# A change to a kernel

A Trainium2 kernel in raw Bass. Each change is traced through the code before it is run; then its result is given, and at the end why.

## The inputs

From the reference program:

~~~python
kernel_name = 'mk_perceiver_d2_seqx_r4_526a19'
~~~

The reference program's inputs, by name, type and shape:

~~~text
x: float32 [16, 64, 256]
ctx_1024: float32 [16, 256, 256]
fside_BxSxS2_0: float32 [16, 64, 256]
mask_BxSxS2_ik1: int32 [16, 64, 256]
L0_xattn_wq_k: float32 [256, 256]
L0_xattn_wq_b: float32 [256]
L0_xattn_wk_k: float32 [256, 256]
L0_xattn_wk_b: float32 [256]
L0_xattn_wv_k: float32 [256, 256]
L0_xattn_wv_b: float32 [256]
L0_xattn_wo_k: float32 [256, 256]
L0_xattn_wo_b: float32 [256]
L0_attn_Wq: float32 [256, 256]
L0_attn_bq: float32 [256]
L0_attn_Wk: float32 [256, 256]
L0_attn_bk: float32 [256]
L0_attn_Wv: float32 [256, 256]
L0_attn_bv: float32 [256]
L0_attn_Wr: float32 [256, 512]
L0_attn_br: float32 [512]
L0_attn_Wo: float32 [256, 256]
L0_attn_bo: float32 [256]
L0_ffn_gate_w: float32 [8, 256]
L0_ffn_gate_b: float32 [8]
L0_ffn_expert_w: float32 [8, 256, 256]
L0_ffn_expert_b: float32 [8, 256]
L1_xattn_W_q: float32 [256, 256]
L1_xattn_b_q: float32 [256]
L1_xattn_W_k: float32 [256, 256]
L1_xattn_b_k: float32 [256]
L1_xattn_W_v: float32 [256, 256]
L1_xattn_b_v: float32 [256]
L1_xattn_W_o: float32 [256, 256]
L1_xattn_b_o: float32 [256]
L1_attn_a_params: float32 [128]
L1_attn_B_w: float32 [256, 256]
L1_attn_C_w: float32 [256, 256]
L1_attn_D: float32 [256]
L1_ffn_norm1_w: float32 [256]
L1_ffn_Wq: float32 [256, 256]
L1_ffn_Wk: float32 [256, 64]
L1_ffn_Wv: float32 [256, 64]
L1_ffn_Wo: float32 [256, 256]
L1_ffn_norm2_w: float32 [256]
L1_ffn_router_w: float32 [256, 8]
L1_ffn_router_b: float32 [8]
L1_ffn_W1: float32 [8, 256, 1024]
L1_ffn_b1: float32 [8, 1024]
L1_ffn_W2: float32 [8, 256, 1024]
L1_ffn_b2: float32 [8, 1024]
L1_ffn_W3: float32 [8, 1024, 256]
L1_ffn_b3: float32 [8, 256]
~~~

## The kernel

This version passes the check below. Parts that the changes do not touch are left out, as marked.

~~~python
from contextlib import ExitStack
import numpy as np
import concourse.bass as bass
from concourse import mybir
F32 = mybir.dt.float32
F16 = mybir.dt.float16
I32 = mybir.dt.int32
U32 = mybir.dt.uint32
ALU = mybir.AluOpType
ACT = mybir.ActivationFunctionType
AX = mybir.AxisListType
P = 128
# ... lines 13 to 15 left out
TILES = TOKENS // P
# ... lines 17 to 36 left out
PACKS = {
# ... lines 38 to 40 left out
    "sa": {"wq": 512, "wk": 512, "wr": 1024, "wv": 512, "wo": 512, "bq": 4, "bk": 2, "br": 4, "bv": D, "bo": D},
# ... lines 42 to 45 left out
    "la": {"wq": 512, "wk": 512, "wv": 512, "wo": 512, "norm1": D, "norm2": D},
    "moe": {"router_w": 16, "router_b": 8, "b3": D},
}
STAGED = ("xa0", "sa", "ffn", "xa1", "ssm", "four", "la")
# ... lines 50 to 52 left out
def hold(eng, signal, n):
    if isinstance(n, int) and n <= 0:
        return
    eng.wait_ge(signal.sem, n + (signal.base + CREDIT))
def at_most(n, top):
    return min(n, top) if isinstance(n, int) else n
# ... lines 59 to 67 left out
def live(k, lag, n):
    return 0 <= k - lag < n if isinstance(k, int) else True
# ... lines 70 to 86 left out
def build(nc, t):
    ctx = ExitStack()
    with ctx:
# ... lines 90 to 236 left out
        inner_counts = {
            **each(TILES, "qk_projected qk_copied v_projected v_summed scored maxima exped p_scaled pv_done o_normed "
                          "projected resid"), **each(2 * TILES, "p_turned pt_copied"), **rows_turned}
        G = {
            "ln": signals(rows_turned),
            "xa0": signals({**cross_counts, "weighted": 2 * SEQS, **each(8 * SEQS, "masked powered"), "negated": SEQS}),
            "sa": signals({**inner_counts, **each(TILES, "r_projected r_taken biased")}),
# ... lines 244 to 250 left out
            "la": signals({**inner_counts, **each(TILES, "shifted squared summed_up row_hi row_lo")}),
        }
        loads = {"x": ["x"], "x_rest": ["x_rest"], "const": ["const"], "xa0": ["xa0"], "sa": ["sa"], "ffn": ["ffn"], "ssm": ["four", "ssm"],
                 "late": ["xa1", "la", "moe"]}
# ... lines 255 to 288 left out
        PREV = {"xa0": "ln", "sa": "xa0", "ffn": "sa", "xa1": "ffn", "ssm": "xa1", "rope": "ssm", "la": "rope"}
        ORDER = ["ln", "xa0", "sa", "ffn", "xa1", "ssm", "rope", "la", "moe"]
# ... lines 291 to 297 left out
        def _(sp):
# ... lines 299 to 326 left out
            if "xa0" in RUN:
# ... lines 328 to 331 left out
                for name in ("sa", "ffn", "four", "ssm"):
# ... lines 333 to 340 left out
            for name in ("xa1", "la", "moe"):
# ... lines 342 to 379 left out
            hold(sp, G["la"]["xt"], TILES)
# ... lines 381 to 398 left out
        def _(pe):
# ... lines 400 to 429 left out
            def cross(st, opening=False):
# ... lines 431 to 478 left out
                def turn_probs(b, s, chunks):
                    pr = probs[:, s * 2048:(s + 1) * 2048].rearrange("p (n k) -> p n k", n=PAIRS)
                    for c in chunks:
# ... lines 482 to 495 left out
                        elif c == 2:
                            hold(pe, g["k_copied"], at_most(b + 4, SEQS))
                            hold(pe, g["pt_act"], 2 * b + 1)
                        else:
                            hold(pe, g["v_summed"], at_most(b + 3, SEQS))
# ... lines 501 to 520 left out
                        last.then_inc(g["scored"].sem, 1)
                def turn_reciprocals(b):
                    hold(pe, g["r_spread"], b + 1)
                    hold(pe, g["o_normed"], b)
                    for f in range(2):
                        last = pe.transpose(M[:, 256 + f * P:256 + (f + 1) * P], spread[:, f * P:(f + 1) * P], ident)
                    last.then_inc(g["r_turned"].sem, 1)
                def mix_values(b, s):
                    turned = pt32[:, s * 2048:(s + 1) * 2048].rearrange("p (n k q) -> p n k q", n=PAIRS, k=2)
                    v = values_of[b % 3].rearrange("p (k n) -> p k n", k=2)
                    hold(pe, g["r_copied"], b + 1)
                    hold(pe, g["pt_act"], 2 * b + 2)
                    hold(pe, g["pt_dve"], 2 * b + 2)
                    hold(pe, g["v_summed"], b + 1)
                    hold(pe, g["o_normed"], b)
                    for f in range(2):
                        for kt in range(2):
                            for j in range(4):
                                n = 4 * f + j
                                last = pe.matmul(M[32 * j:32 * j + 32, f * P:(f + 1) * P],
                                                 v[:, kt, n * 32:(n + 1) * 32], turned[:, n, kt, :],
                                                 start=kt == 0, stop=kt == 1)
                    last.then_inc(g["pv_done"].sem, 1)
                def join_heads(h):
                    hold(pe, g["q_taken"], at_most(h + 3, TILES))
                    hold(pe, g["o_normed"], 2 * h + 2)
                    hold(pe, g["xt"], h)
                    for f in range(2):
                        last = pe.matmul(C[:, 256:512], ot[:, f * P:(f + 1) * P], kc(w["wo"], D)[:, f, :],
                                         start=f == 0, stop=f == 1)
                    last.then_inc(g["projected"].sem, 1)
                if opening:
                    pe.wait_ge(prep_act, 1)
                    project_keys(0)
                    project_values(0)
                    return
                def step(k):
                    if k == 0:
                        if st == "xa0":
                            project_keys(0)
                            turn_first_rows()
                        project_queries(0)
                    elif live(k, 0, SEQS):
                        if k % 2 == 0:
                            project_queries(k // 2)
                        project_keys(k)
                    if live(k, 1, SEQS) and (st == "xa0" or k > 1):
                        project_values(k - 1)
                    if live(k, 3, SEQS):
                        turn_probs(k - 3, (k - 3) % 2, (2,))
                    if k % 2 == 1 and live(k, 5, SEQS):
                        join_heads((k - 5) // 2)
                    if k % 2 == 0 and live(k, 6, SEQS):
                        hold(pe, g["q_taken"], at_most(k // 2 + 1, TILES))
                        turn_rows(g, k // 2 - 3)
                    if live(k, 3, SEQS):
                        turn_probs(k - 3, (k - 3) % 2, (3,))
                        turn_reciprocals(k - 3)
                    if live(k, 1, SEQS):
                        for hf in range(2):
                            score(k - 1, (k - 1) % 2, (k - 1) // 2, hf)
                    if live(k, 2, SEQS):
                        turn_probs(k - 2, k % 2, (0, 1))
                    if live(k, 3, SEQS):
                        mix_values(k - 3, (k - 3) % 2)
                for k in range(CROSS_STEPS):
                    step(k)
            def inner(st):
                g, w, prev = G[st], W[st], G[PREV[st]]
                wq, wk, wv, wo = (kc(w[n], D) for n in ("wq", "wk", "wv", "wo"))
                pe.wait_ge(*loaded[st])
                if st == "sa":
                    wr = kc(w["wr"], 512)
                    hold(pe, prev["masked"], 8 * SEQS)
                    hold(pe, prev["r_copied"], SEQS)
                    hold(pe, prev["pt_dve"], 2 * SEQS)
                    hold(pe, prev["resid"], TILES)
                else:
                    hold(pe, G["ssm"]["resid"], TILES)
                def tile_of_x(i, c):
# ... lines 601 to 607 stand in the diff
                            for c in range(DC):
                                last = pe.matmul(AB[:, at + f * P:at + (f + 1) * P], m[:, c, f * P:(f + 1) * P],
                                                 tile_of_x(i, c), start=c == 0, stop=c == DC - 1)
                    last.then_inc(g["qk_projected"].sem, 1)
                    if st == "sa":
                        hold(pe, g["pt_copied"], 2 * (i - 2) + 2)
                        hold(pe, g["r_taken"], i)
                        for f in range(4):
                            for c in range(DC):
                                last = pe.matmul(AB[:, 512 + f * P:512 + (f + 1) * P], wr[:, c, f * P:(f + 1) * P],
                                                 tile_of_x(i, c), start=c == 0, stop=c == DC - 1)
                        last.then_inc(g["r_projected"].sem, 1)
                def values(i):
                    hold(pe, g["exped" if st == "sa" else "shifted"], i)
                    for c in range(DC):
                        last = pe.matmul(S[:, 256:512], tile_of_x(i, c), wv[:, c, :], start=c == 0, stop=c == DC - 1)
                    last.then_inc(g["v_projected"].sem, 1)
                def score(i):
                    hold(pe, g["qk_copied"], i + 1)
                    for f in range(2):
                        for b in range(2):
                            q = blocks[:, (f * 2 + b) * P:(f * 2 + b + 1) * P]
                            kk = keys[:, f * P + b * SEQ:f * P + (b + 1) * SEQ]
                            for j in range(4):
                                r = slice(32 * j, 32 * j + 32)
                                o = j * 512 + f * P + b * SEQ
                                last = pe.matmul(S[:, o:o + SEQ], q[r, :], kk[r, :], start=st == "la" or f + b == 0,
                                                 stop=st == "la", skip_group_check=st == "sa")
                    if st == "sa":
                        hold(pe, g["r_taken"], i + 1)
                        for f in range(2):
                            for b in range(2):
                                for a in range(2):
                                    for j in range(4):
                                        o = j * 512 + f * P + b * SEQ
                                        row = (f * 2 + a) * P + b * SEQ
                                        both = turns[32 * j:32 * j + 32, row:row + SEQ]
                                        last = pe.matmul(S[a * SEQ:(a + 1) * SEQ, o:o + SEQ], both, both,
                                                         start=False, stop=True, skip_group_check=True)
                    last.then_inc(g["scored"].sem, 1)
# ... lines 648 to 654 stand in the diff
                        hold(pe, g["pt_copied"], 2 * i - 1 + hf)
                        for n in range(4 * hf, 4 * hf + 4):
                            last = pe.transpose(AB[:, n * P:(n + 1) * P], pr[:, n * P:(n + 1) * P], ident)
                        last.then_inc(g["p_turned"].sem, 1)
                def mix_values(i):
                    turned = pt[:, (i % 2) * 2048:(i % 2) * 2048 + 1024]
                    v = v32[:, (i % 2) * 512:(i % 2) * 512 + D]
                    hold(pe, g["pt_copied"], 2 * i + 2)
                    hold(pe, g["v_summed"], i + 1)
                    hold(pe, g["o_normed"], i)
                    hold(pe, g["resid"], i)
                    hold(pe, g["xt"], i - 1)
                    for f in range(2):
                        for b in range(2):
                            r = slice(b * SEQ, (b + 1) * SEQ)
                            for j in range(4):
                                n = 4 * f + j
                                last = pe.matmul((M, C)[b][32 * j:32 * j + 32, f * P:(f + 1) * P],
                                                 v[r, n * 32:(n + 1) * 32], turned[r, (j * 2 + f) * P:(j * 2 + f + 1) * P],
                                                 start=True, stop=True)
                    last.then_inc(g["pv_done"].sem, 1)
                def join_heads(i):
                    hold(pe, g["o_normed"], i + 1)
                    hold(pe, g["resid"], i)
                    for f in range(2):
                        last = pe.matmul(M[:, 256:512], ot[:, f * P:(f + 1) * P], wo[:, f, :], start=f == 0, stop=f == 1)
                    last.then_inc(g["projected"].sem, 1)
                def turn(i):
                    hold(pe, g["normed"], i + 1)
                    hold(pe, g["xt"], i)
                    hold(pe, g["o_normed"], at_most(i + 2, TILES))
                    for c in range(DC):
                        last = pe.transpose(C[:, 256 + c * P:256 + (c + 1) * P], xn[:, c * P:(c + 1) * P], ident)
                    last.then_inc(g["turned"].sem, 1)
                def gate(i):
                    hold(pe, g["xt"], i + 1)
                    hold(pe, g["exped"], at_most(i + 4, TILES))
                    for c in range(DC):
                        last = pe.matmul(S[:, 768 + i * 8:768 + (i + 1) * 8], tile_of_x(i, c),
                                         kc(W["ffn"]["gate_w"], 8)[:, c, :], start=c == 0, stop=c == DC - 1)
                    if i == TILES - 1:
                        last.then_inc(prep_mm, 1)
                def join_tables(part):
                    bw, ct = kc(W["ssm"]["bw"], D), kc(W["ssm"]["ct"], D)
                    fwd, inv = kc(W["four"]["fwd"], D), kc(W["four"]["inv"], D)
                    at, a, b = ((0, bw, fwd), (512, inv, ct))[part]
                    pe.wait_ge(*loaded["ssm"])
                    pe.wait_ge(*loaded["four"])
                    hold(pe, g["pt_copied"], 2 * TILES)
                    for m in range(DC):
                        for k in range(DC):
                            last = pe.matmul(AB[:, at + m * D:at + (m + 1) * D], a[:, k, m * P:(m + 1) * P], b[:, k, :],
                                             start=k == 0, stop=k == DC - 1)
                    if part == 1:
                        last.then_inc(prep_mm, 1)
                if st == "sa":
                    pe.wait_ge(*loaded["ffn"])
                for k in range(INNER_STEPS):
                    if live(k, 1, TILES):
                        values(k - 1)
                    if live(k, 5, TILES) and st == "sa":
# ... lines 716 to 728 stand in the diff
                    if st == "sa" and k in (TILES + 1, TILES + 2):
                        join_tables(k - TILES - 1)
                if st == "sa":
                    gate(TILES - 1)
            if "xa0" in RUN:
                cross("xa0")
            if "sa" in RUN:
                inner("sa")
            if "ffn" in RUN:
                g, w = G["ffn"], W["ffn"]
                pe.matmul(M[:, 8:9], W["four"]["sines"], W["ssm"]["a"], start=True, stop=True).then_inc(prep_mm, 1)
                pe.wait_ge(prep_dve, 2)
                pe.matmul(M[:, 0:8], ones[:, :], hot2[:, 0:8], start=True, stop=True).then_inc(prep_mm, 1)
                we = w["we"].rearrange("p (c e h) -> p c e h", c=DC, e=EXPERTS)
                def unit(c, n):
                    u, e, hh = 16 * c + n, n // 2, n % 2
                    hold(pe, g["relued"], u - 3)
                    for k in range(DC):
                        last = pe.matmul(S[:, (u % 4) * 512:(u % 4 + 1) * 512], we[:, k, e, hh * P:(hh + 1) * P],
                                         XT[:, k, c * CHUNK:(c + 1) * CHUNK], start=k == 0, stop=k == DC - 1)
                    last.then_inc(g["expert"].sem, 1)
                def back(i):
                    c, at = i // 4, (i % 4) * P
                    hold(pe, g["added"], 14 * (c + 1))
                    hold(pe, g["relued"], 16 * (c + 1))
                    if i < 4:
                        hold(pe, g["resid"], i)
                    out = M[:, 256:512] if i < 4 else S[:, (i - 4) * 512:(i - 4) * 512 + D]
                    for hh in range(DC):
                        last = pe.transpose(out[:, hh * P:(hh + 1) * P], unit_sums[:, c, hh, at:at + P], ident)
                    last.then_inc(g["projected"].sem, 1)
                def turn(i):
                    hold(pe, g["xt"], i)
                    turn_rows(g, i)
                for n in range(16):
                    unit(0, n)
                for n in range(16):
                    if n in (2, 5, 8, 11):
                        back((n - 2) // 3)
                    if n in (7, 10, 13):
                        turn((n - 7) // 3)
                    unit(1, n)
                turn(3)
                for i in range(4, TILES):
                    back(i)
                cross("xa1", opening=True)
                for i in range(4, TILES):
                    turn(i)
            if "xa1" in RUN:
                cross("xa1")
            if "ssm" in RUN:
                g, w = G["ssm"], W["ssm"]
                pe.wait_ge(tables, 1)
                hold(pe, G["xa1"]["weighted"], 4 * SEQS)
                pe.transpose(S[:, 1024:1024 + P], tabR[:, :], ident)
                pe.transpose(S[:, 1024 + P:1024 + 2 * P], tabI[:, :], ident).then_inc(prep_mm, 1)
                pe.wait_ge(prep_dve, 5)
                def project(i, s):
                    hold(pe, g["x_copied"], i + 1)
                    hold(pe, g["rotated"], i)
                    for k in range(DC):
                        last = pe.matmul(AB[:, 0:D], xs[:, s * D + k * P:s * D + (k + 1) * P], kc(wb[:, :], D)[:, k, :],
                                         start=k == 0, stop=k == DC - 1)
                    last.then_inc(g["v_projected"].sem, 1)
                def sum_over_time(i, s):
                    hold(pe, g["rotated"], i + 1)
                    hold(pe, g["modulated"], i)
                    for c in range(DC):
                        last = pe.matmul(S[:, c * P:(c + 1) * P], rot[:, s * D + c * P:s * D + (c + 1) * P],
                                         W["const"]["tri"], start=True, stop=True)
                    last.then_inc(g["summed"].sem, 1)
                def out(i, s):
                    hold(pe, g["modulated"], i + 1)
                    hold(pe, g["resid"], i)
                    for c in range(DC):
                        last = pe.matmul(M[:, 256:512], rot2[:, s * D + c * P:s * D + (c + 1) * P],
                                         kc(cg[:, :], D)[:, c, :], start=c == 0, stop=c == DC - 1)
                    last.then_inc(g["projected"].sem, 1)
                def step(k, s, h):
                    if live(k, 1, TILES):
                        sum_over_time(k - 1, 1 - s)
                    if live(k, 0, TILES):
                        project(k, s)
# ... lines 812 to 823 left out
            if "la" in RUN:
                inner("la")
            w = W["moe"]
            pe.wait_ge(*loaded["moe"])
            hold(pe, G["la"]["xt"], TILES)
# ... lines 829 to 923 left out
        def _(act):
# ... lines 925 to 1006 left out
            def inner(st, scale):
                g = G[st]
                def copy_probs(i):
                    for hf in range(2):
                        hold(act, g["p_turned"], 2 * i + hf + 1)
                        o = (i % 2) * 2048 + hf * 512
                        act.activation(pt[:, o:o + 512], AB[:, hf * 512:(hf + 1) * 512], ACT.Copy)\
                           .then_inc(g["pt_copied"].sem, 1)
                def exps(i, heads):
                    hold(act, g["maxima"], i + 1)
                    s = i % 2
                    for n in heads:
                        p = probs[:, s * 2048 + n * SEQ:s * 2048 + (n + 1) * SEQ]
                        o = (n // 4) * 512 + (n % 4) * SEQ
                        last = act.activation(p, p if st == "la" else S[:, o:o + SEQ], ACT.Exp, scale=scale,
# ... lines 1022 to 1025 left out
                for k in range(INNER_STEPS):
                    if live(k, 4, TILES):
# ... lines 1028 to 1031 left out
                        if st == "la":
# ... lines 1033 to 1038 left out
                    if live(k, 3, TILES) and st == "la":
# ... lines 1040 to 1047 left out
            if "sa" in RUN:
                inner("sa", SA_SCALE)
# ... lines 1050 to 1096 left out
            if "la" in RUN:
                inner("la", LA_SCALE)
# ... lines 1099 to 1142 left out
        def _(pool):
# ... lines 1144 to 1256 left out
            def inner(st):
                g, w, prev = G[st], W[st], G[PREV[st]]
                pool.wait_ge(*loaded[st])
                for k in range(INNER_STEPS):
                    if live(k, 0, TILES) and st == "sa":
                        hold(pool, prev["normed"], k + 1)
                        add_bias(g, k, w["bo"], prev["resid"])
                    if live(k, 3, TILES):
                        if st == "sa":
# ... lines 1266 to 1270 left out
                    if live(k, 4, TILES) and st == "la":
# ... lines 1272 to 1275 left out
                    if st == "sa":
# ... lines 1277 to 1285 left out
            if "sa" in RUN:
                inner("sa")
# ... lines 1288 to 1356 left out
            if "la" in RUN:
                inner("la")
            hold(pool, G["la"]["row_lo"], TILES)
# ... lines 1360 to 1373 left out
        def _(dve):
# ... lines 1375 to 1406 left out
            def cross(st):
# ... lines 1408 to 1418 left out
                def sum_values(b):
                    hold(dve, g["v_projected"], b + 1)
                    hold(dve, g["pv_done"], b - 2)
                    settle()
                    dve.tensor_tensor(values_of[b % 3].rearrange("p (k n) -> p k n", k=2),
                                      AB[:, 512:1024].rearrange("p (k n) -> p k n", k=2),
                                      w["bv"].unsqueeze(1).broadcast_to([P, 2, D]), ALU.add)\
                       .then_inc(g["v_summed"].sem, 1)
# ... lines 1427 to 1458 left out
                def row_maxima(b, s):
                    banks = S.rearrange("p (j f k) -> p f j k", j=4, f=2)
                    hold(dve, g["scored"], b + 1)
                    for hf in range(2):
                        dve.tensor_reduce(mx[:, s * HEADS + 4 * hf:s * HEADS + 4 * hf + 4], banks[:, hf, :, :],
                                          AX.X, ALU.max, negate=True).then_inc(g["maxima"].sem, 1)
# ... lines 1465 to 1477 left out
                def step(k):
                    h = k // 2
                    if live(k, 2, SEQS):
                        (mask_scores if st == "xa0" else row_maxima)(k - 2, k % 2)
# ... lines 1482 to 1494 left out
                    if live(k, 1, SEQS):
                        sum_values(k - 1)
# ... lines 1497 to 1503 left out
                for k in range(CROSS_STEPS):
                    step(k)
            def inner(st, scale):
                g, w = G[st], W[st]
                dve.wait_ge(*loaded[st])
                def copy_queries_and_keys(i):
                    hold(dve, g["qk_projected"], i + 1)
                    q = AB[:, 0:256].rearrange("p (f b q) -> p f b q", f=2, b=2)
                    out = blocks.rearrange("p (f b a q) -> p f b a q", f=2, b=2, a=2)
                    for par in range(2):
                        mask = K["par_x"][:, par:par + 1]
                        if st == "sa":
                            for f in range(2):
                                chain.mark(dve.tensor_scalar(out[:, f, :, par, :], q[:, f, :, :], mask,
                                                             w["bq"][:, par * 2 + f:par * 2 + f + 1], ALU.mult, ALU.add))
                        else:
                            chain.mark(dve.tensor_scalar(out[:, :, :, par, :], q, mask, None, ALU.mult))
                    chain.join()
                    if st == "sa":
                        last = dve.tensor_tensor(keys.rearrange("p (f n) -> p f n", f=2),
                                                 AB[:, 256:512].rearrange("p (f n) -> p f n", f=2),
                                                 w["bk"].unsqueeze(2).broadcast_to([P, 2, P]), ALU.add)
                    else:
                        last = dve.tensor_copy(keys, AB[:, 256:512])
                    last.then_inc(g["qk_copied"].sem, 1)
                def copy_turns(i):
                    hold(dve, g["r_projected"], i + 1)
                    dve.tensor_tensor(turns.rearrange("p (f n) -> p f n", f=4),
                                      AB[:, 512:1024].rearrange("p (f n) -> p f n", f=4),
                                      w["br"].unsqueeze(2).broadcast_to([P, 4, P]), ALU.add).then_inc(g["r_taken"].sem, 1)
                def sum_values(i):
                    hold(dve, g["v_projected"], i + 1)
                    hold(dve, g["scored"], i + 1)
                    out = v32[:, (i % 2) * 512:(i % 2) * 512 + D]
                    if st == "sa":
                        sums = dve.tensor_tensor(out, S[:, 256:512], w["bv"], ALU.add)
                    else:
                        sums = dve.tensor_copy(out, S[:, 256:512])
                    sums.then_inc(g["v_summed"].sem, 1)
                def row_maxima(i, s):
                    hold(dve, g["scored"], i + 1)
                    src = S.rearrange("p (j o) -> p j o", j=4)[:, :, 0:256]
                    m = mx[:, s * HEADS:(s + 1) * HEADS]
                    if st == "la":
                        p = probs[:, s * 2048:s * 2048 + 1024]
                        for j in range(4):
                            last = dve.tensor_tensor(p[:, j * 256:(j + 1) * 256].rearrange("p (n k) -> p n k", k=SEQ),
                                                     src[:, j, :].rearrange("p (n k) -> p n k", k=SEQ),
                                                     K["causal"].unsqueeze(1).broadcast_to([P, 4, SEQ]), ALU.add)
                            if j < 3:
                                chain.mark(last)
                        last.then_inc(g["shifted"].sem, 1)
                        hold(dve, g["shifted"], i + 1)
                        chain.join()
                        chain.link(dve.tensor_reduce(m, p.rearrange("p (n k) -> p n k", k=SEQ), AX.X, ALU.max, negate=True))
                    else:
                        chain.link(dve.tensor_reduce(m.rearrange("p (j n) -> p j n", j=4),
                                                     src.rearrange("p j (n k) -> p j n k", k=SEQ), AX.X, ALU.max,
                                                     negate=True))
                    dve.tensor_scalar(m, m, scale, None, ALU.mult).then_inc(g["maxima"].sem, 1)
                def scale_probs(i, s):
                    hold(dve, g["exped"], i + 1)
                    r = rsum[:, s * HEADS:(s + 1) * HEADS]
                    chain.link(dve.reciprocal(r, ssum[:, s * HEADS:(s + 1) * HEADS]))
                    p = probs[:, s * 2048:s * 2048 + 1024].rearrange("p (n k) -> p n k", k=SEQ)
                    dve.tensor_tensor(p, p, r.unsqueeze(2).broadcast_to([P, HEADS, SEQ]), ALU.mult)\
                        .then_inc(g["p_scaled"].sem, 1)
                def gather_outputs(i):
                    hold(dve, g["pv_done"], i + 1)
                    both = [bank[:, 0:256].rearrange("p (f a q) -> p f a q", f=2, a=2) for bank in (M, C)]
                    for b in range(2):
                        part = scratch[:, 512 + b * P:512 + (b + 1) * P].rearrange("p (f q) -> p f q", f=2)
                        chain.mark(dve.tensor_scalar(part, both[b][:, :, 0, :], K["par_x"][:, 0:1], None, ALU.mult))
                    chain.join()
                    for b in range(2):
                        part = scratch[:, 512 + b * P:512 + (b + 1) * P].rearrange("p (f q) -> p f q", f=2)
                        last = dve.scalar_tensor_tensor(out=ot[:, :].rearrange("p (f q) -> p f q", f=2)[:, :, b * SEQ:(b + 1) * SEQ],
                                                        in0=both[b][:, :, 1, :], scalar=K["par_x"][:, 1:2], in1=part,
                                                        op0=ALU.mult, op1=ALU.add)
                        if b == 0:
# ... lines 1584 to 1594 stand in the diff
                        if st == "sa":
                            add_output(g, k - 3, M[:, 256:512])
                            tile_stats(g, k - 3)
                        else:
# ... lines 1599 to 1605 stand in the diff
                        if st == "sa":
                            normalise(g, k - 3, xn[:, :])
                        else:
                            hold(dve, g["rstd"], k - 2)
                            hold(dve, g["row_lo"], k - 3)
                            dve.scalar_tensor_tensor(out=xn[:, :], in0=tile(xn_all, k - 3), scalar=rstd[:, :],
                                                     in1=w["norm2"], op0=ALU.mult, op1=ALU.mult)\
                               .then_inc(g["normed"].sem, 1)
                    if live(k, 0, TILES) and st == "sa":
                        copy_turns(k)
                    chain.restart()
            def by_tile(v):
                return v.rearrange("p (t e) -> p t e", e=8)
            def tiles_of(row):
                return row.unsqueeze(1).broadcast_to([P, TILES, 8])
            if "xa0" in RUN:
                cross("xa0")
            if "sa" in RUN:
                inner("sa", SA_SCALE)
            if "ffn" in RUN:
                g, w = G["ffn"], W["ffn"]
                dve.wait_ge(*loaded["ffn"])
                dve.wait_ge(prep_mm, 2)
                chain.link(dve.tensor_tensor(by_tile(logit[:, :]), by_tile(S[:, 768:832]), tiles_of(w["gate_b"]), ALU.add))
                dve.sem_inc(prep_dve, 1)
                for i in range(TILES):
                    r = slice(i * 8, (i + 1) * 8)
                    chain.mark(dve.max(top[:, r], logit[:, r]))
                chain.join()
                for i in range(TILES):
                    r = slice(i * 8, (i + 1) * 8)
                    chain.mark(dve.max_index(topi[:, r], top[:, r], logit[:, r]))
                chain.join()
                chain.link(dve.tensor_copy(topf[:, :], topi[:, :]))
                for rank, dst in ((0, hot), (1, hot2)):
                    chain.mark(dve.tensor_tensor(by_tile(dst[:, :]), tiles_of(K["iota"][:, 0:8]),
                                                 by_tile(topf[:, :])[:, :, rank:rank + 1].broadcast_to([P, TILES, 8]),
                                                 ALU.is_equal))
                chain.join()
                chain.link(dve.tensor_tensor(hot[:, :], hot[:, :], hot2[:, :], ALU.add))
                dve.tensor_reduce(hot2[:, 0:8], hot[:, :].rearrange("p (t e) -> p e t", e=8), AX.X, ALU.add)\
                   .then_inc(prep_dve, 1)
                dve.wait_ge(prep_mm, 4)
                chain.mark(dve.tensor_copy(omega, M[:, 8:9]))
                chain.link(dve.tensor_scalar(counts[:, :], M[:, 0:8], 1.0 / (2 * TOKENS), None, ALU.mult))
                dve.tensor_tensor(bec[:, :].rearrange("p (e f) -> p e f", e=8), w["be"].rearrange("p (e f) -> p e f", e=8),
                                  counts[:, :].unsqueeze(2).broadcast_to([P, 8, 2]), ALU.mult).then_inc(prep_dve, 1)
                chain.link(dve.tensor_tensor(sq, omega, omega, ALU.mult))
                chain.link(dve.tensor_scalar(den, sq, 1.0, None, ALU.add))
                chain.link(dve.reciprocal(sq2, den))
                chain.link(dve.tensor_scalar(sq, sq, -1.0, 1.0, ALU.mult, ALU.add))
                chain.link(dve.tensor_tensor(lr, sq, sq2, ALU.mult))
                dve.tensor_scalar(li, omega, sq2, -2.0, ALU.mult, ALU.mult).then_inc(prep_dve, 1)
                dve.wait_ge(prep_dve, 4)
                chain.restart()
                def add_unit(c, n):
                    a = 14 * c + n - 2
                    hold(dve, g["relued"], 16 * c + n + 1)
                    hold(dve, g["added"], a - 1)
                    total = unit_sums[:, c, n % 2, :]
                    dve.tensor_tensor(total, total, relu[:, a % 4, :], ALU.add).then_inc(g["added"].sem, 1)
                def open_tile(i):
                    add_output(g, i, M[:, 256:512] if i < 4 else S[:, (i - 4) * 512:(i - 4) * 512 + D])
                    chain.link(dve.bn_stats(stat6[:, :], tile(x, i)))
                    dve.bn_aggr(mv_pair[:, 2 * (i % 4):2 * (i % 4) + 2], stat6[:, :]).then_inc(g["stats"].sem, 1)
                def close_tile(i):
                    hold(dve, g["rstd"], i + 1)
                    hold(dve, g["turned"], i)
                    dve.tensor_scalar(xn[:, :], tile(x, i), mv_pair[:, 2 * (i % 4):2 * (i % 4) + 1],
                                      rstd_pair[:, i % 4:i % 4 + 1], ALU.subtract, ALU.mult).then_inc(g["normed"].sem, 1)
                for n in range(2, 16):
                    add_unit(0, n)
                for n in range(16):
                    if n >= 2:
                        add_unit(1, n)
                    if n in (2, 5, 8, 11):
                        open_tile((n - 2) // 3)
                    if n in (5, 8, 11, 14):
                        close_tile((n - 5) // 3)
                for i in range(4, TILES):
# ... lines 1686 to 1727 left out
            if "rope" in RUN:
                g = G["rope"]
                dve.wait_ge(*loaded["la"])
                def step(k, s, h):
# ... lines 1732 to 1734 left out
                    chain.link(dve.scalar_tensor_tensor(out=xr, in0=tile(xn_all, k), scalar=rstd2[:, s:s + 1],
                                                        in1=W["la"]["norm1"], op0=ALU.mult, op1=ALU.mult))
# ... lines 1737 to 1746 left out
            if "la" in RUN:
                inner("la", LA_SCALE)
# ... lines 1749 to 1813 left out
            hold(dve, G["la"]["summed_up"], TILES)
# ... lines 1815 to 1911 left out
def lay_out(v):
# ... lines 1913 to 1931 left out
    out["sa"] = pack("sa", {"wq": channels_first(a["Wq"]), "wk": channels_first(a["Wk"]),
# ... lines 1933 to 1946 left out
    out["la"] = pack("la", {"wq": channels_first(f["Wq"]), "wk": channels_first(wk), "wv": channels_first(wv),
# ... lines 1948 to 1978 left out
~~~

## The check

Each version is built for the chip and then run in the instruction-level simulator with its race detector on. The run must end, and the outputs must be finite and agree with the reference within bounds. A version can fail by a data race, a semaphore race, a deadlock, NaN or inf, wrong values, a read of memory that it has not written, or a refusal by the build. The simulator fills memory that was never written with NaN and refuses most reads of bytes that still belong to an earlier tile. The race detector takes semaphore waits and drains, with what follows from them, as order. Queue order serves between TensorE's matmuls and transposes, except in the row-tile case below; on another engine it does not order a compute instruction's write after an earlier compute instruction's read, whatever the distance. It also counts as data races, when nothing orders them, two engines on one PSUM bank and 32-partition quadrant, reads included; two matmuls from different row tiles of one tiling mode into one bank and quadrant; and two Pool instructions in which different Q7 cores both read or both write the same 16 partitions, the cores being counted from each operand's start partition. A wait on an engine's compute instruction covers its earlier compute instructions. Most reads of SBUF or PSUM bytes last written under another tensor's name are refused, padding included.

## Change 1, to the kernel above

~~~diff
--- before.py
+++ after.py
@@ -601,7 +601,7 @@
                     return XT[:, c, i * P:(i + 1) * P]
                 def project(i):
                     hold(pe, prev["xt"], i + 1)
-                    hold(pe, g["pt_copied"], 2 * (i - 2) + 1)
+                    hold(pe, g["pt_copied"], 2 * (i - (2 if st == "sa" else 3)) + 1)
                     hold(pe, g["qk_copied"], i)
                     for at, m in ((0, wq), (256, wk)):
                         for f in range(2):
@@ -648,7 +648,7 @@
                 def turn_probs(i):
                     pr = probs[:, (i % 2) * 2048:(i % 2) * 2048 + 1024]
                     hold(pe, g["p_scaled"], i + 1)
-                    hold(pe, g["qk_copied"], at_most(i + 2, TILES))
+                    hold(pe, g["qk_copied"], at_most(i + (2 if st == "sa" else 3), TILES))
                     for hf in range(2):
                         if hf == 1 and st == "sa":
                             hold(pe, g["r_taken"], at_most(i + 2, TILES))
@@ -716,13 +716,17 @@
                         gate(k - 5)
                     if live(k, 1, TILES):
                         score(k - 1)
+                    if live(k, 0, TILES) and st == "la":
+                        project(k)
                     if live(k, 4, TILES):
                         turn(k - 4)
+                    if live(k, 3, TILES) and st == "la":
+                        join_heads(k - 3)
                     if live(k, 2, TILES):
                         turn_probs(k - 2)
-                    if live(k, 3, TILES):
+                    if live(k, 3, TILES) and st == "sa":
                         join_heads(k - 3)
-                    if live(k, 0, TILES):
+                    if live(k, 0, TILES) and st == "sa":
                         project(k)
                     if live(k, 2, TILES):
                         mix_values(k - 2)
@@ -1584,11 +1588,17 @@
                             chain.mark(last)
                     last.then_inc(g["o_normed"].sem, 1)
                 for k in range(INNER_STEPS):
+                    if st == "la":
+                        if live(k, 1, TILES):
+                            sum_values(k - 1)
+                            row_maxima(k - 1, (k - 1) % 2)
+                        if live(k, 0, TILES):
+                            copy_queries_and_keys(k)
                     if live(k, 3, TILES):
                         gather_outputs(k - 3)
                     if live(k, 2, TILES):
                         scale_probs(k - 2, k % 2)
-                    if live(k, 1, TILES):
+                    if live(k, 1, TILES) and st == "sa":
                         sum_values(k - 1)
                         row_maxima(k - 1, (k - 1) % 2)
                     if live(k, 3, TILES):
@@ -1599,7 +1609,7 @@
                             hold(dve, g["projected"], k - 2)
                             dve.tensor_tensor(tile(xn_all, k - 3), M[:, 256:512], tile(xn_all, k - 3), ALU.add)\
                                .then_inc(g["resid"].sem, 1)
-                    if live(k, 0, TILES):
+                    if live(k, 0, TILES) and st == "sa":
                         copy_queries_and_keys(k)
                     if live(k, 3, TILES):
                         hold(dve, g["turned"], k - 3)
~~~

### Trace

Step 1, the diff in order.
- `project`: the `pt_copied` wait becomes `2 * (i - 3) + 1` for "la". It guards AB[:, 0:512].
- `turn_probs`: the `qk_copied` wait becomes `min(i + 3, TILES)` for "la". It guards the same bank.
- PE loop, "la": `project(k)` moves ahead of `turn(k-4)`, and `join_heads(k-3)` ahead of `turn_probs(k-2)`. "sa" keeps its order.
- DVE loop, "la": `sum_values(k-1)`, `row_maxima(k-1)` and `copy_queries_and_keys(k)` move ahead of `gather_outputs(k-3)` and `scale_probs(k-2)`. They touch v32, probs, mx, blocks and keys.
- The old `sum_values`/`row_maxima` and `copy_queries_and_keys` calls are now for "sa" only.

Step 2, AB bank 0 before `project(k)`. AB[:, 0:512] is 2 KiB of fp32, one bank. The last transposes into it are now `turn_probs(k-3)` of step k-1. ACT reads them in `copy_probs(k-3)`, whose hf=0 copy is increment 2(k-3)+1 of `pt_copied`. At k=3 the wait is 1, which is tile 0's first half. At k=7 it is 9, tile 4's first half. At k=0, 1 and 2 it is -5, -3 and -1, and `hold` returns; no "la" transposes exist yet. The hf=1 copy reads AB[:, 512:1024], another bank, which "la" `project` never writes. DVE's read of the former queries is closed by `qk_copied >= k`.

Step 3, AB bank 0 before `turn_probs(k-2)`. It now overwrites the result of `project(k)`. With i=k-2 the wait is min(k+1, 8): 3 at k=2, after copy(2), and 8 at k=7, 8 and 9. `TILES` matches x's eight tiles (gate columns 768:832 in groups of 8). Is the previous transpose taken? `hold(pe, g["pt_copied"], 2 * i - 1 + hf)` covers each half of tile i-1. DVE reading queries and ACT reading probabilities cannot meet in this bank, since one must finish before PE refills it for the other.

Step 4, v32 reuse. `sum_values(k-1)` writes slot (k-1)%2, which `mix_values(k-3)` read. The former order had `hold(dve, g["pv_done"], i + 1)` of gather(k-3) in front of it, and that wait now comes later. Does anything replace it? `hold(dve, g["scored"], i + 1)` with i=k-1 waits on score(k-1) of PE step k. `mix_values(k-3)` is the end of PE step k-1, so it is earlier on PE, and a wait on an engine's compute instruction covers its earlier compute instructions. At k=3, scored 3 covers mix(0), the reader of slot 0.

Step 5, probs and mx reuse. `row_maxima(k-1)` writes probs slot (k-1)%2. PE's reader `turn_probs(k-3)` ran in step k-1, before score(k-1). DVE's own read in `scale_probs(k-3)` needs more than queue order: turn_probs(k-3) waited `p_scaled` k-2, and DVE then waits `scored` k, so the path is complete. ACT's exps(k-3) ended before `exped` k-2, which DVE awaited in step k-1. That also frees mx. The new neighbour `scale_probs(k-2)` works on the other slot.

Step 6, blocks and keys. `copy_queries_and_keys(k)` overwrites what score(k-1) reads. `row_maxima(k-1)` directly before it has waited `scored` k. At k=0 it is the only one of the moved calls, as before. At k=8 no copy is live.

Step 7, bank S. values(k-1) waits `shifted` k-1, which follows sum_values(k-2) on DVE, so that read of S[:, 256:512] is finished. score(k-1) follows on PE. The other reader is the causal add that produces `shifted`; the later reduction reads probs. Nothing here depended on gather or scale coming first.

Step 8, M and C. `join_heads(k-3)` writes M[:, 256:512] after `o_normed` k-2 and `resid` k-3, so gather(k-3)'s read of M and the former residual read are finished. `mix_values(k-2)` still waits `resid` k-2 and `xt` k-3, after both join(k-3) and turn(k-4). `turn(k-4)` waits `o_normed` k-2, closing gather(k-3)'s read of C. Two other reuses go through `pv_done` k-2, still awaited by gather(k-3): join(k-4) precedes mix(k-3) on PE, which frees ot, and mix(k-3) waited `o_normed` k-3, which orders DVE's scratch reuse.

Step 9, can the engines block each other? Middle trip, k=5. PE: values(4) needs shifted 4 and score(4) needs qk_copied 5, both from DVE step 4. project(5) needs pt_copied 5, ACT's first copy of tile 2, whose transposes were issued in PE step 4. DVE: sum(4) and maxima(4) go on scored 5, copy(5) on qk_projected 6, gather(2) on pv_done 3 from PE step 4. PE turn(1) needs o_normed 3, which lies behind copy(5); that copy needs project(5), now issued before turn(1). join(2) follows. turn_probs(3) needs p_scaled 4, from scale(3), after copy(5). mix(3) needs resid 3, which follows join(2). No cycle shows.

Step 10, ACT's place in that. Its body is partly left out, so its order within a step is unseen. Copies of tile k-3 were formerly needed before project(k-1), hence before exps(k-1), so they can sit behind exps(k-2) at most, and that needs maxima k-1 from DVE step k-1. The tile work printed at lag 3 and lag 4 would, for ACT step k-1, need resid and turned values of step k-1, which PE and DVE have issued before step k. Pool's "la" body is also left out.

Step 11, first and last trips. k=0: project(0) then copy(0). k=1: values, score, project(1) against sum, maxima, copy(1). k=2: turn_probs(0) needs p_scaled 1 and exps(0), and the latter waits only for maxima 1. k=8: turn(4), join(5), turn_probs(6) with no projection. k=10: gather(7) on pv_done 8 from step 9, then join(7). The increments of each signal stay at their former counts.

Step 12, the chain helper. Its class is not printed. In "la", maxima marks three adds, joins and links; copy marks two and joins; gather leaves one mark at b=0, and scale's link follows as before. At k=10 gather's mark comes with no link after it in both orders. `chain.restart()` still ends every step. The operands are the same instructions as before, so their legality is unchanged.

Step 13, weighing. No printed line gives a fault. The riskiest access is `sum_values(k-1)` writing v32 ahead of the `pv_done` wait, and `hold(dve, g["scored"], i + 1)` closes it through PE order. The next is AB bank 0, closed by the two adjusted counts, which fit the new order exactly. What remains is the hidden ACT and Pool ordering. The forecast is a pass.

Verdict before the run: it passes the check (chance of passing: 87 in 100).

### Result

The version passed the check. It also gave the right result on a Trainium2 chip.

## Why change 1 passed

A near version deadlocked:

~~~text
DeadlockException: Deadlock detected!
simulate(): machine quiescent with 26 timeline(s) still parked — deadlock:
  core 0 I-13772: parked on SemWait { wait: SyncWait { sync_type: semaphore, id: 124, ant_name: Some("p_turned"), wait_mode: sem_ge_imm, wait_value: Some(146), wait_reg: None }, receive_overhead_ns: 8 }
  core 0 I-16073: parked on SemWait { wait: SyncWait { sync_type: semaphore, id: 146, ant_name: Some("squared"), wait_mode: sem_ge_imm, wait_value: Some(10), wait_reg: None }, receive_overhead_ns: 35 }
[cut]
~~~

From that version to this one:

~~~diff
--- before.py
+++ after.py
@@ -602,5 +602,5 @@
                 def project(i):
                     hold(pe, prev["xt"], i + 1)
-                    hold(pe, g["pt_copied"], 2 * (i - 2) + 1)
+                    hold(pe, g["pt_copied"], 2 * (i - (2 if st == "sa" else 3)) + 1)
                     hold(pe, g["qk_copied"], i)
                     for at, m in ((0, wq), (256, wk)):
@@ -649,5 +649,5 @@
                     pr = probs[:, (i % 2) * 2048:(i % 2) * 2048 + 1024]
                     hold(pe, g["p_scaled"], i + 1)
-                    hold(pe, g["qk_copied"], at_most(i + 2, TILES))
+                    hold(pe, g["qk_copied"], at_most(i + (2 if st == "sa" else 3), TILES))
                     for hf in range(2):
                         if hf == 1 and st == "sa":
~~~

In "la", PE now issues `project(k)` before `turn_probs(k - 2)`. The easiest break is the wait at the head of `project`. With `2 * (i - (2 if st == "sa" else 3)) + 1`, it asks at k=3 for `pt_copied` 1, the first copy of tile 0, whose transposes PE issued in step 2.

The near version keeps `2 * (i - 2) + 1`. At k=2 that is also 1, but `turn_probs(0)` stands behind `project(2)` on the same in-order queue. PE would then wait for ACT's copy, and ACT's `hold(act, g["p_turned"], 2 * i + hf + 1)` for transposes that PE never reaches. The message shows an instruction parked on `p_turned`, likely this one; the absolute value includes an unprinted base and credit. The `squared` wait is likely downstream. The rule comes from the code: an instruction cannot wait on work queued behind it on its own engine.

The other differing line concerns data, not the deadlock. `at_most(i + (2 if st == "sa" else 3), TILES)` makes `turn_probs(k - 2)` wait for `copy_queries_and_keys(k)`. By the printed code `i + 2` would leave the same order through another wait: `hold(pe, g["p_scaled"], i + 1)` waits for `scale_probs(k - 2)`, which DVE now issues after `copy_queries_and_keys(k)` in the same step, and a wait on an engine's compute instruction covers its earlier compute instructions (not run). The raised count states that order directly.

The trace in hindsight. The forecast was right. Step 2 decided it, with the wait of 1 at k=3. Step 3 recounts the other adjusted wait, min(k+1, 8), and these are the two lines in which the near version differs. Step 9 follows the middle trip without finding a cycle, though it does not state that the old count would block at k=2.

Step 10 rested on the left-out ACT and Pool bodies and inferred ACT's order; step 12 rested on the unprinted chain class. The pass settles both doubts for the simulator, and the separate chip run gave the right result.

To carry over. When a producer is moved ahead of a consumer that shares its PSUM bank on one engine's queue, recount the waits of both: the moved one must not wait on work now queued behind it, and the one left behind must wait for the new tenant's reader.
